# A change to a kernel

A Trainium2 kernel in Tile. Each change is traced through the code before it is run; then its result is given, and at the end why.

## The kernel

This version passes the check below.

~~~python
from contextlib import ExitStack
import concourse.bass as bass
import concourse.tile as tile
from concourse import mybir
from concourse.masks import make_identity
from concourse._compat import with_exitstack
FP = mybir.dt.float32
AF = mybir.ActivationFunctionType
ALU = mybir.AluOpType
AX = mybir.AxisListType
PSUM = bass.MemoryType.PSUM
DRAM = bass.MemoryType.DRAM
@with_exitstack
def kernel_body(
    ctx: ExitStack,
    tc: tile.TileContext,
    x: bass.AP,
    norm_scale: bass.AP,
    in_w: bass.AP,
    in_b: bass.AP,
    conv_w: bass.AP,
    conv_b: bass.AP,
    xproj_w: bass.AP,
    dt_w: bass.AP,
    dt_b: bass.AP,
    A_log: bass.AP,
    D: bass.AP,
    out_w: bass.AP,
    out_b: bass.AP,
    W_uv: bass.AP,
    b_uv: bass.AP,
    gamma: bass.AP,
    beta: bass.AP,
    W_out: bass.AP,
    b_out: bass.AP,
    router_w: bass.AP,
    w_gate: bass.AP,
    w_up: bass.AP,
    w_down: bass.AP,
    out: bass.AP,
):
    nc = tc.nc
    P = 128
    B, T, H = x.shape
    I = out_w.shape[0]
    N = A_log.shape[1]
    R = dt_w.shape[0]
    K = conv_w.shape[0]
    E, _, F = w_gate.shape
    NI = I // P
    GB = 2
    G = GB * T
    NG = B // GB
    NT = G // P
    NC = 2
    XW = R + 2 * N
    FC = [(f, min(P, F - f)) for f in range(0, F, P)]
    NF = len(FC)
    NK = E * NF
    LEAD = 4
    SE = W_out.shape[0]
    NE = SE // P
    LN_EPS = 1e-5
    RMS_EPS = 1e-6
    const = ctx.enter_context(tc.tile_pool(name="const", bufs=1))
    resid = ctx.enter_context(tc.tile_pool(name="resid", bufs=NG))
    norm = ctx.enter_context(tc.tile_pool(name="norm", bufs=1))
    mam = ctx.enter_context(tc.tile_pool(name="mam", bufs=1))
    scan = ctx.enter_context(tc.tile_pool(name="scan", bufs=2))
    ffn = ctx.enter_context(tc.tile_pool(name="ffn", bufs=2))
    small = ctx.enter_context(tc.tile_pool(name="small", bufs=2))
    att = ctx.enter_context(tc.tile_pool(name="att", bufs=1))
    dram = ctx.enter_context(tc.tile_pool(name="dram", bufs=2, space=DRAM))
    ps_m = ctx.enter_context(tc.tile_pool(name="ps_m", bufs=1, space=PSUM))
    ps_lane = [
        ctx.enter_context(tc.tile_pool(name=f"ps_lane{i}", bufs=2, space=PSUM)) for i in range(2)
    ]
    def load_x(g):
        t = resid.tile([P, NT, H], FP, tag="x", name=f"x_{g}")
        nc.sync.dma_start(
            t, x[g * GB : (g + 1) * GB].rearrange("b (c p) h -> p (b c) h", p=P)
        )
        return t
    xs = [load_x(0)]
    rows = {}
    vecs = const.tile([32, P], FP, name="vecs")
    nc.vector.memset(vecs, 0.0)
    nrow = 0
    for name, src in (
        ("norm_scale", norm_scale.rearrange("(c p) -> c p", p=P)),
        ("in_b", in_b.rearrange("(c p) -> c p", p=P)),
        ("conv_w", conv_w.rearrange("k (c p) -> (k c) p", p=P)),
        ("conv_b", conv_b.rearrange("(c p) -> c p", p=P)),
        ("dt_b", dt_b.rearrange("(c p) -> c p", p=P)),
        ("D", D.rearrange("(c p) -> c p", p=P)),
        ("b_uv", b_uv.rearrange("(c p) -> c p", p=P)),
        ("gamma", gamma),
        ("beta", beta),
        ("out_b", out_b.rearrange("(c p) -> c p", p=P)),
        ("b_out", b_out.rearrange("(c p) -> c p", p=P)),
    ):
        n = src.shape[0]
        nc.scalar.dma_start(vecs[nrow : nrow + n, :], src)
        rows[name] = nrow
        nrow += n
    in_w_sb = const.tile([P, in_w.shape[1]], FP, name="in_w_sb")
    nc.sync.dma_start(in_w_sb, in_w)
    xproj_sb = const.tile([P, NI, XW], FP, name="xproj_sb")
    nc.scalar.dma_start(xproj_sb, xproj_w.rearrange("(c p) w -> p c w", p=P))
    dt_w_sb = const.tile([R, I], FP, name="dt_w_sb")
    nc.scalar.dma_start(dt_w_sb, dt_w)
    a_sb = const.tile([P, NI, N], FP, name="a_sb")
    nc.sync.dma_start(a_sb, A_log.rearrange("(c p) n -> p c n", p=P))
    out_w_sb = const.tile([P, NI, H], FP, name="out_w_sb")
    nc.sync.dma_start(out_w_sb, out_w.rearrange("(c p) h -> p c h", p=P))
    xs += [load_x(g) for g in range(1, NG)]
    router_sb = const.tile([P, E], FP, name="router_sb")
    nc.gpsimd.dma_start(router_sb, router_w)
    wg_sb = const.tile([P, E, F], FP, name="wg_sb")
    wu_sb = const.tile([P, E, F], FP, name="wu_sb")
    wd_sb = const.tile([P, E, len(FC), H], FP, name="wd_sb")
    for h0 in range(0, E, E // 2):
        es = slice(h0, h0 + E // 2)
        nc.gpsimd.dma_start(wg_sb[:, es, :], w_gate[es].rearrange("e h f -> h e f"))
        nc.gpsimd.dma_start(wu_sb[:, es, :], w_up[es].rearrange("e h f -> h e f"))
        for j, (f0, fn) in enumerate(FC):
            nc.gpsimd.dma_start(
                wd_sb[:fn, es, j, :],
                w_down[es, f0 : f0 + fn, :].rearrange("e f h -> f e h"),
            )
    wuv_sb = const.tile([P, W_uv.shape[1]], FP, name="wuv_sb")
    nc.gpsimd.dma_start(wuv_sb, W_uv)
    wout_sb = const.tile([P, NE, H], FP, name="wout_sb")
    nc.gpsimd.dma_start(wout_sb, W_out.rearrange("(c p) h -> p c h", p=P))
    b_v_row = const.tile([1, SE], FP, name="b_v_row")
    nc.gpsimd.dma_start(
        b_v_row, b_uv[SE : 2 * SE].rearrange("(o h) -> o h", o=1)
    )
    ident = const.tile([P, P], FP, name="ident")
    make_identity(nc, ident)
    ones_row = const.tile([1, P], FP, name="ones_row")
    nc.vector.memset(ones_row, 1.0)
    half = const.tile([P, NT], FP, name="half")
    nc.vector.memset(half, -0.5)
    decay = [const.tile([P, NC, GB, T], FP, name=f"decay{i}") for i in range(3)]
    for t in decay:
        nc.vector.memset(t[:, :, :, 0:1], 0.0)
    zero = const.tile([P, 1], FP, name="zero")
    nc.vector.memset(zero, 0.0)
    rank = const.tile([P, NT, E], FP, name="rank")
    for e in range(E):
        nc.vector.memset(rank[:, :, e : e + 1], float(E - e))
    one = const.tile([P, 1], FP, name="one")
    nc.vector.memset(one, 1.0)
    m_turn = [0]
    def m_bank(shape, name):
        m_turn[0] ^= 1
        return ps_m.tile(shape, FP, tag=f"y{m_turn[0]}", name=name)
    class Lane:
        def __init__(self, key, bank):
            self.key, self.bank = key, bank
        def tile(self, pool, shape, tag, name, **kw):
            return pool.tile(shape, FP, tag=f"{tag}{self.key}", name=name, **kw)
    def lane_bank(lanes):
        i = [0]
        def bank(shape, name):
            i[0] += 1
            return ps_lane[lanes[i[0] % len(lanes)]].tile(shape, FP, tag="gu", name=name)
        return bank
    cols_ps = m_bank([P, 512], "cols_ps")
    nc.tensor.transpose(cols_ps[:, :32], vecs, ident[:32, :32])
    cols = const.tile([P, 32], FP, name="cols")
    nc.vector.tensor_copy(cols, cols_ps[:, :32])
    def col(name, i=0):
        r = rows[name] + i
        return cols[:, r : r + 1]
    q_gb = const.tile([P, 2], FP, name="q_gb")
    nc.vector.tensor_scalar_mul(q_gb[:, 0:1], col("gamma", 0), 1.0 / T)
    nc.vector.tensor_scalar_mul(q_gb[:, 1:2], col("beta", 0), 1.0 / T)
    nc.scalar.activation(a_sb, a_sb, AF.Exp, bias=zero)
    nc.vector.tensor_scalar_mul(a_sb, a_sb, -1.0)
    turn = [0]
    STOP = object()
    def layernorm(xg, name, lane, rms=False):
        st = lane.tile(small, [P, NT, nc.vector.BN_STATS_DIM], "st", name=f"st_{name}")
        mv = lane.tile(small, [P, NT, nc.vector.BN_AGGR_DIM], "mv", name=f"mv_{name}")
        for t in range(NT):
            nc.vector.bn_stats(st[:, t, :], xg[:, t, :])
            nc.vector.bn_aggr(mv[:, t, :], st[:, t, :])
        rstd = lane.tile(small, [P, NT], "rstd", name=f"rstd_{name}")
        nc.gpsimd.tensor_scalar(rstd, mv[:, :, 1], LN_EPS, None, ALU.add)
        nc.gpsimd.tensor_tensor(rstd, rstd, half, ALU.pow)
        if rms:
            rr = lane.tile(small, [P, NT], "rr", name=f"rr_{name}")
            nc.gpsimd.tensor_tensor(rr, rstd, rstd, ALU.mult)
            nc.gpsimd.tensor_tensor(rr, rr, mv[:, :, 1], ALU.mult)
            nc.gpsimd.tensor_scalar(rr, rr, RMS_EPS, None, ALU.add)
            nc.gpsimd.tensor_tensor(rr, rr, half, ALU.pow)
            nc.gpsimd.tensor_tensor(rstd, rstd, rr, ALU.mult)
        xn = lane.tile(norm, [P, NT, H], "xn", name=f"xn_{name}")
        for t in range(NT):
            nc.vector.tensor_scalar(
                xn[:, t, :], xg[:, t, :], mv[:, t, 0:1], rstd[:, t : t + 1],
                ALU.subtract, ALU.mult,
            )
        return xn
    def transposed(xn, name, lane, scale=None):
        ps = lane.bank([P, NT, P], f"tp_{name}")
        for t in range(NT):
            nc.tensor.transpose(ps[:, t, :], xn[:, t, :], ident)
        xT = lane.tile(norm, [P, G], "xT", name=f"xT_{name}")
        flat = ps.rearrange("p t q -> p (t q)")
        if scale is None:
            nc.scalar.copy(xT, flat)
        else:
            nc.scalar.mul(xT, flat, scale)
        return xT
    def add_back(xg, psT, name, lane, bias=None):
        oT = lane.tile(norm, [P, G], "oT", name=f"oT_{name}")
        if bias is None:
            nc.scalar.copy(oT, psT)
        else:
            nc.scalar.activation(oT, psT, AF.Identity, bias=bias)
        ps = lane.bank([P, NT, H], f"ot_{name}")
        for t in range(NT):
            nc.tensor.transpose(ps[:, t, :], oT[:, t * P : (t + 1) * P], ident)
        nc.vector.tensor_add(xg, xg, ps)
    def project_back(xg, srcT, w_sb, bias, name, lane):
        ps = lane.bank([P, G], f"pb_{name}")
        for c in range(len(srcT)):
            nc.tensor.matmul(
                ps, lhsT=w_sb[:, c, :], rhs=srcT[c], start=(c == 0), stop=(c == len(srcT) - 1)
            )
        add_back(xg, ps, name, lane, bias)
    lane_m = Lane("m", m_bank)
    def mamba(g):
        xg = xs[g]
        xT = transposed(
            layernorm(xg, f"m{g}", lane_m, rms=True), f"m{g}", lane_m, scale=col("norm_scale")
        )
        yield
        h = []
        for c in range(NI):
            ps = m_bank([P, G], f"hid_{g}_{c}")
            nc.tensor.matmul(ps, lhsT=in_w_sb[:, c * P : (c + 1) * P], rhs=xT, start=True, stop=True)
            hp = mam.tile([P, GB, K - 1 + T], FP, tag="hp", name=f"hp_{g}_{c}")
            nc.gpsimd.memset(hp[:, :, 0 : K - 1], 0.0)
            nc.scalar.activation(
                hp[:, :, K - 1 :], ps.rearrange("p (b t) -> p b t", b=GB),
                AF.Identity, bias=col("in_b", c),
            )
            cv = mam.tile([P, GB, T], FP, tag="ex", name=f"cv_{g}_{c}")
            nc.vector.tensor_scalar_mul(cv, hp[:, :, 0:T], col("conv_w", c))
            for k in range(1, K):
                nc.vector.scalar_tensor_tensor(
                    cv, hp[:, :, k : k + T], col("conv_w", k * NI + c), cv,
                    ALU.mult, ALU.add,
                )
            hc = mam.tile([P, G], FP, tag=f"h{c}", name=f"h_{g}_{c}")
            nc.scalar.activation(
                hc, cv.rearrange("p b t -> p (b t)"), AF.Silu, bias=col("conv_b", c)
            )
            h.append(hc)
            yield
        gate = []
        for c in range(NI):
            ps = m_bank([P, G], f"gat_{g}_{c}")
            w0 = I + c * P
            nc.tensor.matmul(ps, lhsT=in_w_sb[:, w0 : w0 + P], rhs=xT, start=True, stop=True)
            gc = mam.tile([P, G], FP, tag=f"g{c}", name=f"g_{g}_{c}")
            nc.scalar.activation(gc, ps, AF.Silu, bias=col("in_b", NI + c))
            gate.append(gc)
        ps = m_bank([P, G], f"xpj_{g}")
        for c in range(NI):
            nc.tensor.matmul(ps[:XW, :], lhsT=xproj_sb[:, c, :], rhs=h[c], start=(c == 0), stop=(c == NI - 1))
        xpj = mam.tile([XW, G], FP, tag="xpj", name=f"xpj_sb_{g}")
        nc.scalar.copy(xpj, ps[:XW, :])
        bc = dram.tile([2 * N, G], FP, tag="bc", name=f"bc_{g}")
        nc.sync.dma_start(bc, xpj[R:XW, :])
        yield
        delta, du = [], []
        for c in range(NI):
            ps = m_bank([P, G], f"dt_{g}_{c}")
            nc.tensor.matmul(ps, lhsT=dt_w_sb[:, c * P : (c + 1) * P], rhs=xpj[:R, :], start=True, stop=True)
            dl = mam.tile([P, G], FP, tag=f"dl{c}", name=f"dl_{g}_{c}")
            ex = mam.tile([P, G], FP, tag="ex", name=f"ex_{g}_{c}")
            ww = mam.tile([P, G], FP, tag="ww", name=f"ww_{g}_{c}")
            nc.scalar.activation(ex, ps, AF.Abs, bias=col("dt_b", c))
            nc.scalar.activation(dl, ps, AF.Relu, bias=col("dt_b", c))
            nc.scalar.activation(ex, ex, AF.Exp, bias=zero, scale=-1.0)
            nc.scalar.activation(ww, ex, AF.Identity, bias=one)
            nc.vector.scalar_tensor_tensor(ex, ww, 1.0, ex, ALU.subtract, ALU.subtract)
            nc.scalar.activation(ww, ww, AF.Ln, bias=zero)
            nc.vector.tensor_sub(ww, ww, ex)
            nc.vector.tensor_add(dl, dl, ww)
            dc = mam.tile([P, G], FP, tag=f"du{c}", name=f"du_{g}_{c}")
            nc.vector.tensor_mul(dc, dl, h[c])
            delta.append(dl)
            du.append(dc)
            yield
        ys = [ps_m.tile([P, G], FP, tag=f"y{c}", name=f"y_{g}_{c}") for c in range(NI)]
        for q in range(N // NC):
            bt = scan.tile([P, NC, G], FP, tag="bt", name=f"bt_{g}_{q}")
            ct = scan.tile([P, NC, G], FP, tag="ct", name=f"ct_{g}_{q}")
            n0 = q * NC
            nc.sync.dma_start(bt, bc[n0 : n0 + NC, :].partition_broadcast(P))
            nc.sync.dma_start(ct, bc[N + n0 : N + n0 + NC, :].partition_broadcast(P))
            for c in range(NI):
                da = decay[turn[0] % len(decay)]
                turn[0] += 1
                for n in range(NC):
                    nc.scalar.activation(
                        da[:, n, :, 1:], delta[c].rearrange("p (b t) -> p b t", b=GB)[:, :, 1:],
                        AF.Exp, bias=zero, scale=a_sb[:, c, n0 + n : n0 + n + 1],
                    )
                st = scan.tile([P, NC, G], FP, tag="st", name=f"st_{g}_{q}_{c}")
                nc.vector.tensor_mul(
                    st, bt, du[c].unsqueeze(1).to_broadcast([P, NC, G])
                )
                flat = st.rearrange("p n t -> p (n t)")
                nc.vector.tensor_tensor_scan(
                    flat, da.rearrange("p n b t -> p (n b t)"), flat, 0.0, ALU.mult, ALU.add
                )
                nc.vector.tensor_mul(st, st, ct)
                nc.vector.tensor_add(st[:, 0, :], st[:, 0, :], st[:, 1, :])
                nc.tensor.matmul(
                    ys[c], lhsT=ident, rhs=st[:, 0, :], start=(n0 == 0), stop=(n0 + NC == N)
                )
                yield
        for c in range(NI):
            nc.vector.scalar_tensor_tensor(du[c], h[c], col("D", c), ys[c], ALU.mult, ALU.add)
            nc.vector.tensor_mul(du[c], du[c], gate[c])
        project_back(xg, du, out_w_sb, col("out_b"), f"m{g}", lane_m)
        yield
    def moe(g, which, lane):
        nm = f"{which}{g}"
        xg = xs[g]
        xT = transposed(layernorm(xg, nm, lane), nm, lane)
        lg = lane.bank([P, NT, E], f"lg_{nm}")
        for t in range(NT):
            nc.tensor.matmul(
                lg[:, t, :], lhsT=xT[:, t * P : (t + 1) * P], rhs=router_sb,
                start=True, stop=True,
            )
        def stile(tag, wide=True):
            shape = [P, NT, E] if wide else [P, NT]
            return lane.tile(small, shape, tag, name=f"{tag}_{nm}")
        def wide(t):
            return t.unsqueeze(2).to_broadcast([P, NT, E])
        pr = stile("pr")
        mx = stile("mx", False)
        nc.vector.tensor_reduce(mx, lg, AX.X, ALU.max)
        nc.vector.tensor_tensor(pr, lg, wide(mx), ALU.subtract)
        nc.scalar.activation(pr, pr, AF.Exp, bias=zero)
        def pick(p, tag):
            top, oh = stile(f"top{tag}", False), stile(f"oh{tag}")
            first = stile("first", False)
            nc.vector.tensor_reduce(top, p, AX.X, ALU.max)
            nc.vector.tensor_tensor(oh, p, wide(top), ALU.is_equal)
            nc.vector.tensor_mul(oh, oh, rank)
            nc.vector.tensor_reduce(first, oh, AX.X, ALU.max)
            nc.vector.tensor_tensor(oh, oh, wide(first), ALU.is_equal)
            return oh
        oh1 = pick(pr, "1")
        rest_pr = stile("rest")
        nc.vector.scalar_tensor_tensor(rest_pr, oh1, -4.0, pr, ALU.mult, ALU.add)
        oh2 = pick(rest_pr, "2")
        nc.vector.tensor_add(oh1, oh1, oh2)
        nc.vector.tensor_mul(pr, pr, oh1)
        nc.vector.tensor_reduce(mx, pr, AX.X, ALU.add)
        nc.vector.reciprocal(mx, mx)
        we = lane.tile(small, [P, E, NT], "we", name=f"we_{nm}")
        nc.vector.tensor_mul(we.rearrange("p e t -> p t e"), pr, wide(mx))
        weT_ps = lane.bank([E * NT, P], f"weT_ps_{nm}")
        nc.tensor.transpose(weT_ps, we.rearrange("p e t -> p (e t)"), ident)
        weT = lane.tile(small, [E * NT, P], "weT", name=f"weT_{nm}")
        nc.scalar.copy(weT, weT_ps)
        wrow = lane.tile(dram, [E, G], "wrow", name=f"wrow_{nm}")
        nc.gpsimd.dma_start(wrow.rearrange("e (t p) -> (e t) p", p=P), weT)
        def gate(i):
            e, j = divmod(i, NF)
            f0, fn = FC[j]
            gp = lane.bank([P, G], f"gp_{nm}_{e}_{j}")
            nc.tensor.matmul(gp[:fn, :], lhsT=wg_sb[:, e, f0 : f0 + fn], rhs=xT, start=True, stop=True)
            sg = lane.tile(ffn, [P, G], "sg", name=f"sg_{nm}_{e}_{j}", bufs=LEAD + 2)
            nc.scalar.activation(sg[:fn, :], gp[:fn, :], AF.Silu, bias=zero[:fn, :])
            return sg
        wx = {}
        def weighted(e):
            wb = lane.tile(ffn, [P, 2, G], "wb", name=f"wb_{nm}_{e}")
            nc.gpsimd.dma_start(wb, wrow[e : e + 2, :].partition_broadcast(P))
            nc.vector.tensor_mul(wb, wb, xT.unsqueeze(1).to_broadcast([P, 2, G]))
            wx[e] = wx[e + 1] = wb
        def up(i, sg):
            e, j = divmod(i, NF)
            f0, fn = FC[j]
            if j == 0 and e % 2 == 0:
                weighted(e)
            ps = lane.bank([P, G], f"up_{nm}_{e}_{j}")
            nc.tensor.matmul(
                ps[:fn, :], lhsT=wu_sb[:, e, f0 : f0 + fn], rhs=wx[e][:, e % 2, :], start=True, stop=True
            )
            it = lane.tile(ffn, [P, G], "it", name=f"it_{nm}_{e}_{j}", bufs=4)
            nc.vector.tensor_mul(it[:fn, :], ps[:fn, :], sg[:fn, :])
            return it
        dn = ps_lane[g % 2].tile([P, G], FP, tag="dn", name=f"dn_{nm}", bufs=1)
        def down(i, it):
            e, j = divmod(i, NF)
            fn = FC[j][1]
            nc.tensor.matmul(
                dn, lhsT=wd_sb[:fn, e, j, :], rhs=it[:fn, :], start=(i == 0), stop=(i == NK - 1)
            )
        sgs = {i: gate(i) for i in range(LEAD)}
        yield
        its = {}
        for i in range(NK):
            if i + LEAD < NK:
                sgs[i + LEAD] = gate(i + LEAD)
            its[i] = up(i, sgs.pop(i))
            if i >= NF:
                down(i - NF, its.pop(i - NF))
            if i % NF == NF - 1:
                yield
        for i in range(NK - NF, NK):
            down(i, its.pop(i))
        add_back(xg, dn, nm, lane)
        yield
    def attention(g, lane):
        xg = xs[g]
        xT = transposed(layernorm(xg, f"a{g}", lane), f"a{g}", lane)
        uT = []
        for c in range(NE):
            ps = lane.bank([P, G], f"u_{g}_{c}")
            nc.tensor.matmul(ps, lhsT=wuv_sb[:, c * P : (c + 1) * P], rhs=xT, start=True, stop=True)
            u = att.tile([P, G], FP, tag=f"u{c}", name=f"uT_{g}_{c}")
            nc.scalar.activation(u, ps, AF.Silu, bias=col("b_uv", c))
            uT.append(u)
        ps = lane.bank([P, G], f"base_{g}")
        nc.tensor.matmul(ps, lhsT=wuv_sb[:, 2 * SE : 2 * SE + P], rhs=xT, start=True, stop=True)
        base = att.tile([P, G], FP, tag="base", name=f"baseT_{g}")
        nc.scalar.activation(base, ps, AF.Silu, bias=col("b_uv", 2 * NE))
        qT = att.tile([P, G], FP, tag="q", name=f"qT_{g}")
        nc.vector.tensor_scalar(qT, base, q_gb[:, 0:1], q_gb[:, 1:2], ALU.mult, ALU.add)
        kT = att.tile([P, G], FP, tag="k", name=f"kT_{g}")
        nc.vector.tensor_scalar(kT, base, col("gamma", 1), col("beta", 1), ALU.mult, ALU.add)
        v = att.tile([P, NT, SE], FP, tag="v", name=f"v_{g}")
        for t0 in range(0, NT, 2):
            ps = lane.bank([P, 2, SE], f"v_{g}_{t0}")
            for i in range(2):
                t = t0 + i
                nc.tensor.matmul(ps[:, i, :], lhsT=ones_row, rhs=b_v_row, start=True, stop=False)
                nc.tensor.matmul(
                    ps[:, i, :], lhsT=xT[:, t * P : (t + 1) * P], rhs=wuv_sb[:, SE : 2 * SE],
                    start=False, stop=True,
                )
            nc.scalar.activation(v[:, t0 : t0 + 2, :], ps, AF.Silu, bias=zero)
        yield
        MC = T // P
        for b in range(GB):
            s = slice(b * T, (b + 1) * T)
            ps = lane.bank([P, MC, T], f"sc_{g}_{b}")
            for m in range(MC):
                k0 = b * T + m * P
                nc.tensor.matmul(ps[:, m, :], lhsT=kT[:, k0 : k0 + P], rhs=qT[:, s], start=True, stop=True)
            sq = att.tile([P, MC, T], FP, tag="base", name=f"sq_{g}_{b}")
            nc.scalar.activation(sq, ps, AF.Relu, bias=zero)
            nc.vector.tensor_mul(sq, sq, sq)
            ps = lane.bank([P, NE, T], f"av_{g}_{b}")
            for c in range(NE):
                for m in range(MC):
                    nc.tensor.matmul(
                        ps[:, c, :], lhsT=v[:, b * MC + m, c * P : (c + 1) * P], rhs=sq[:, m, :],
                        start=(m == 0), stop=(m == MC - 1),
                    )
            for c in range(NE):
                nc.vector.tensor_mul(uT[c][:, s], uT[c][:, s], ps[:, c, :])
            yield
        project_back(xg, uT, wout_sb, col("b_out"), f"a{g}", lane)
        yield
    def rest(g):
        own = Lane(g % 2, lane_bank([g % 2]))
        both = Lane(g % 2, lane_bank([0, 1]))
        yield from moe(g, "p", both if g == 0 else own)
        yield from attention(g, own)
        yield from moe(g, "r", both if g == NG - 1 else own)
        nc.sync.dma_start(
            out[g * GB : (g + 1) * GB].rearrange("b (c p) h -> p (b c) h", p=P), xs[g]
        )
        yield
    MAMBA, REST = 2 + 2 * NI + NI * N // NC + 1, 2 * (2 + E) + 4 + GB
    lanes = []
    for g in range(NG):
        lanes.append([mamba(g), g - 1.01, 1.0 / MAMBA])
        lanes.append([rest(g), float(g), 2.0 / REST])
    while lanes:
        lane = min(lanes, key=lambda l: (l[1], -l[2]))
        lane[1] += lane[2]
        if next(lane[0], STOP) is STOP:
            lanes.remove(lane)
_INS = [
    'L0_attn_a_x', 'L0_attn_a_norm_scale', 'L0_attn_a_in_w', 'L0_attn_a_in_b',
    'L0_attn_a_conv_w', 'L0_attn_a_conv_b', 'L0_attn_a_xproj_w', 'L0_attn_a_dt_w',
    'L0_attn_a_dt_b', 'L0_attn_a_A_log', 'L0_attn_a_D', 'L0_attn_a_out_w',
    'L0_attn_a_out_b', 'L0_attn_b_W_uv', 'L0_attn_b_b_uv', 'L0_attn_b_gamma',
    'L0_attn_b_beta', 'L0_attn_b_W_out', 'L0_attn_b_b_out', 'L0_ffn_router_w',
    'L0_ffn_w_gate', 'L0_ffn_w_up', 'L0_ffn_w_down',
]
_OUTS = [((8, 256, 128), 'float32')]
def kernel(**inputs):
    import numpy as _np
    import concourse.bacc as _bacc
    import concourse.tile as _tile
    from concourse import mybir as _mybir
    from concourse.bass_utils import run_bass_kernel_spmd as _run
    nc = _bacc.Bacc("TRN2", target_bir_lowering=False, num_devices=1)
    arrays, args = {}, []
    for name in _INS:
        a = _np.ascontiguousarray(inputs[name])
        arrays[f"in_{name}_dram"] = a
        args.append(nc.dram_tensor(f"in_{name}_dram", a.shape, _mybir.dt.from_np(a.dtype), kind="ExternalInput").ap())
    for i, (shape, dtype) in enumerate(_OUTS):
        dt = _mybir.dt.from_np(_np.dtype(dtype))
        args.append(nc.dram_tensor(f"out_{i}_dram", shape, dt, kind="ExternalOutput").ap())
    with _tile.TileContext(nc) as tc:
        kernel_body(tc, *args)
    r = _run(nc, [arrays], core_ids=[0])
    got = tuple(r.results[0][f"out_{i}_dram"] for i in range(len(_OUTS)))
    return got[0]
~~~

## The check

Each version is built for the chip and then run in the instruction-level simulator with its race detector on. The run must end, and the outputs must be finite and agree with the reference within bounds. A version can fail by a data race, a semaphore race, a deadlock, NaN or inf, wrong values, a read of memory that it has not written, or a refusal by the build. The simulator fills memory that was never written with NaN and refuses most reads of bytes that still belong to an earlier tile. Tile gives a tile its slot at its first write; tiles of one tag take their slots in the order in which the code first writes them, while other ready work may be reordered; a deadlock over slots is found when the kernel is built. The race detector takes semaphore waits and drains, with what follows from them, as order. Queue order serves between TensorE's matmuls and transposes, except in the row-tile case below; on another engine it does not order a compute instruction's write after an earlier compute instruction's read, whatever the distance. It also counts as data races, when nothing orders them, two engines on one PSUM bank and 32-partition quadrant, reads included; two matmuls from different row tiles of one tiling mode into one bank and quadrant; and two Pool instructions in which different Q7 cores both read or both write the same 16 partitions, the cores being counted from each operand's start partition. A wait on an engine's compute instruction covers its earlier compute instructions. Most reads of SBUF or PSUM bytes last written under another tensor's name are refused, padding included.

## Change 1, to the kernel above

~~~diff
--- before.py
+++ after.py
@@ -48,22 +48,24 @@
     K = conv_w.shape[0]
     E, _, F = w_gate.shape
     NI = I // P
-    GB = 2
-    G = GB * T
-    NG = B // GB
-    NT = G // P
-    NC = 2
+    SIZES = [1] + [2] * ((B - 2) // 2) + [1]
+    NG = len(SIZES)
+    GB_MAX = max(SIZES)
+    G_MAX = GB_MAX * T
+    NT_MAX = G_MAX // P
+    CHUNK = 4
     XW = R + 2 * N
     FC = [(f, min(P, F - f)) for f in range(0, F, P)]
     NF = len(FC)
     NK = E * NF
+    AHEAD = 0.1
     LEAD = 4
     SE = W_out.shape[0]
     NE = SE // P
     LN_EPS = 1e-5
     RMS_EPS = 1e-6
     const = ctx.enter_context(tc.tile_pool(name="const", bufs=1))
-    resid = ctx.enter_context(tc.tile_pool(name="resid", bufs=NG))
+    resid = ctx.enter_context(tc.tile_pool(name="resid", bufs=1))
     norm = ctx.enter_context(tc.tile_pool(name="norm", bufs=1))
     mam = ctx.enter_context(tc.tile_pool(name="mam", bufs=1))
     scan = ctx.enter_context(tc.tile_pool(name="scan", bufs=2))
@@ -75,11 +77,12 @@
     ps_lane = [
         ctx.enter_context(tc.tile_pool(name=f"ps_lane{i}", bufs=2, space=PSUM)) for i in range(2)
     ]
+    def batches(t, g):
+        b0 = sum(SIZES[:g])
+        return t[b0 : b0 + SIZES[g]].rearrange("b (c p) h -> p (b c) h", p=P)
     def load_x(g):
-        t = resid.tile([P, NT, H], FP, tag="x", name=f"x_{g}")
-        nc.sync.dma_start(
-            t, x[g * GB : (g + 1) * GB].rearrange("b (c p) h -> p (b c) h", p=P)
-        )
+        t = resid.tile([P, SIZES[g] * T // P, H], FP, tag=f"x{g}", name=f"x_{g}")
+        nc.sync.dma_start(t, batches(x, g))
         return t
     xs = [load_x(0)]
     rows = {}
@@ -140,14 +143,14 @@
     make_identity(nc, ident)
     ones_row = const.tile([1, P], FP, name="ones_row")
     nc.vector.memset(ones_row, 1.0)
-    half = const.tile([P, NT], FP, name="half")
+    half = const.tile([P, NT_MAX], FP, name="half")
     nc.vector.memset(half, -0.5)
-    decay = [const.tile([P, NC, GB, T], FP, name=f"decay{i}") for i in range(3)]
+    decay = [const.tile([P, CHUNK, T], FP, name=f"decay{i}") for i in range(3)]
     for t in decay:
-        nc.vector.memset(t[:, :, :, 0:1], 0.0)
+        nc.vector.memset(t[:, :, 0:1], 0.0)
     zero = const.tile([P, 1], FP, name="zero")
     nc.vector.memset(zero, 0.0)
-    rank = const.tile([P, NT, E], FP, name="rank")
+    rank = const.tile([P, NT_MAX, E], FP, name="rank")
     for e in range(E):
         nc.vector.memset(rank[:, :, e : e + 1], float(E - e))
     one = const.tile([P, 1], FP, name="one")
@@ -182,6 +185,7 @@
     turn = [0]
     STOP = object()
     def layernorm(xg, name, lane, rms=False):
+        NT = xg.shape[1]
         st = lane.tile(small, [P, NT, nc.vector.BN_STATS_DIM], "st", name=f"st_{name}")
         mv = lane.tile(small, [P, NT, nc.vector.BN_AGGR_DIM], "mv", name=f"mv_{name}")
         for t in range(NT):
@@ -189,13 +193,13 @@
             nc.vector.bn_aggr(mv[:, t, :], st[:, t, :])
         rstd = lane.tile(small, [P, NT], "rstd", name=f"rstd_{name}")
         nc.gpsimd.tensor_scalar(rstd, mv[:, :, 1], LN_EPS, None, ALU.add)
-        nc.gpsimd.tensor_tensor(rstd, rstd, half, ALU.pow)
+        nc.gpsimd.tensor_tensor(rstd, rstd, half[:, 0:NT], ALU.pow)
         if rms:
             rr = lane.tile(small, [P, NT], "rr", name=f"rr_{name}")
             nc.gpsimd.tensor_tensor(rr, rstd, rstd, ALU.mult)
             nc.gpsimd.tensor_tensor(rr, rr, mv[:, :, 1], ALU.mult)
             nc.gpsimd.tensor_scalar(rr, rr, RMS_EPS, None, ALU.add)
-            nc.gpsimd.tensor_tensor(rr, rr, half, ALU.pow)
+            nc.gpsimd.tensor_tensor(rr, rr, half[:, 0:NT], ALU.pow)
             nc.gpsimd.tensor_tensor(rstd, rstd, rr, ALU.mult)
         xn = lane.tile(norm, [P, NT, H], "xn", name=f"xn_{name}")
         for t in range(NT):
@@ -205,10 +209,11 @@
             )
         return xn
     def transposed(xn, name, lane, scale=None):
+        NT = xn.shape[1]
         ps = lane.bank([P, NT, P], f"tp_{name}")
         for t in range(NT):
             nc.tensor.transpose(ps[:, t, :], xn[:, t, :], ident)
-        xT = lane.tile(norm, [P, G], "xT", name=f"xT_{name}")
+        xT = lane.tile(norm, [P, NT * P], "xT", name=f"xT_{name}")
         flat = ps.rearrange("p t q -> p (t q)")
         if scale is None:
             nc.scalar.copy(xT, flat)
@@ -216,17 +221,19 @@
             nc.scalar.mul(xT, flat, scale)
         return xT
     def add_back(xg, psT, name, lane, bias=None):
-        oT = lane.tile(norm, [P, G], "oT", name=f"oT_{name}")
+        NT = xg.shape[1]
+        oT = lane.tile(norm, [P, NT, P], "xn", name=f"oT_{name}")
+        flat = oT.rearrange("p t q -> p (t q)")
         if bias is None:
-            nc.scalar.copy(oT, psT)
+            nc.scalar.copy(flat, psT)
         else:
-            nc.scalar.activation(oT, psT, AF.Identity, bias=bias)
+            nc.scalar.activation(flat, psT, AF.Identity, bias=bias)
         ps = lane.bank([P, NT, H], f"ot_{name}")
         for t in range(NT):
-            nc.tensor.transpose(ps[:, t, :], oT[:, t * P : (t + 1) * P], ident)
+            nc.tensor.transpose(ps[:, t, :], oT[:, t, :], ident)
         nc.vector.tensor_add(xg, xg, ps)
     def project_back(xg, srcT, w_sb, bias, name, lane):
-        ps = lane.bank([P, G], f"pb_{name}")
+        ps = lane.bank([P, xg.shape[1] * P], f"pb_{name}")
         for c in range(len(srcT)):
             nc.tensor.matmul(
                 ps, lhsT=w_sb[:, c, :], rhs=srcT[c], start=(c == 0), stop=(c == len(srcT) - 1)
@@ -235,6 +242,9 @@
     lane_m = Lane("m", m_bank)
     def mamba(g):
         xg = xs[g]
+        GB = SIZES[g]
+        G = GB * T
+        NC = CHUNK // GB
         xT = transposed(
             layernorm(xg, f"m{g}", lane_m, rms=True), f"m{g}", lane_m, scale=col("norm_scale")
         )
@@ -306,7 +316,7 @@
             nc.sync.dma_start(bt, bc[n0 : n0 + NC, :].partition_broadcast(P))
             nc.sync.dma_start(ct, bc[N + n0 : N + n0 + NC, :].partition_broadcast(P))
             for c in range(NI):
-                da = decay[turn[0] % len(decay)]
+                da = decay[turn[0] % len(decay)].rearrange("p (n b) t -> p n b t", b=GB)
                 turn[0] += 1
                 for n in range(NC):
                     nc.scalar.activation(
@@ -322,10 +332,15 @@
                     flat, da.rearrange("p n b t -> p (n b t)"), flat, 0.0, ALU.mult, ALU.add
                 )
                 nc.vector.tensor_mul(st, st, ct)
-                nc.vector.tensor_add(st[:, 0, :], st[:, 0, :], st[:, 1, :])
-                nc.tensor.matmul(
-                    ys[c], lhsT=ident, rhs=st[:, 0, :], start=(n0 == 0), stop=(n0 + NC == N)
-                )
+                terms = NC
+                if g > 0:
+                    terms //= 2
+                    nc.vector.tensor_add(st[:, :terms, :], st[:, :terms, :], st[:, terms:, :])
+                for n in range(terms):
+                    nc.tensor.matmul(
+                        ys[c], lhsT=ident, rhs=st[:, n, :],
+                        start=(n0 + n == 0), stop=(n0 + NC == N and n == terms - 1),
+                    )
                 yield
         for c in range(NI):
             nc.vector.scalar_tensor_tensor(du[c], h[c], col("D", c), ys[c], ALU.mult, ALU.add)
@@ -335,8 +350,12 @@
     def moe(g, which, lane):
         nm = f"{which}{g}"
         xg = xs[g]
+        NT = SIZES[g] * T // P
+        G = NT * P
         xT = transposed(layernorm(xg, nm, lane), nm, lane)
-        lg = lane.bank([P, NT, E], f"lg_{nm}")
+        def sum_bank(shape, name):
+            return ps_lane[g % 2].tile(shape, FP, tag="dn", name=name, bufs=1)
+        lg = sum_bank([P, NT, E], f"lg_{nm}")
         for t in range(NT):
             nc.tensor.matmul(
                 lg[:, t, :], lhsT=xT[:, t * P : (t + 1) * P], rhs=router_sb,
@@ -352,12 +371,22 @@
         nc.vector.tensor_reduce(mx, lg, AX.X, ALU.max)
         nc.vector.tensor_tensor(pr, lg, wide(mx), ALU.subtract)
         nc.scalar.activation(pr, pr, AF.Exp, bias=zero)
+        yield
+        def gate(i):
+            e, j = divmod(i, NF)
+            f0, fn = FC[j]
+            gp = lane.bank([P, G], f"gp_{nm}_{e}_{j}")
+            nc.tensor.matmul(gp[:fn, :], lhsT=wg_sb[:, e, f0 : f0 + fn], rhs=xT, start=True, stop=True)
+            sg = lane.tile(ffn, [P, G], "sg", name=f"sg_{nm}_{e}_{j}", bufs=LEAD + 2)
+            nc.scalar.activation(sg[:fn, :], gp[:fn, :], AF.Silu, bias=zero[:fn, :])
+            return sg
+        sgs = {i: gate(i) for i in range(LEAD)}
         def pick(p, tag):
             top, oh = stile(f"top{tag}", False), stile(f"oh{tag}")
             first = stile("first", False)
             nc.vector.tensor_reduce(top, p, AX.X, ALU.max)
             nc.vector.tensor_tensor(oh, p, wide(top), ALU.is_equal)
-            nc.vector.tensor_mul(oh, oh, rank)
+            nc.vector.tensor_mul(oh, oh, rank[:, 0:NT, :])
             nc.vector.tensor_reduce(first, oh, AX.X, ALU.max)
             nc.vector.tensor_tensor(oh, oh, wide(first), ALU.is_equal)
             return oh
@@ -371,20 +400,13 @@
         nc.vector.reciprocal(mx, mx)
         we = lane.tile(small, [P, E, NT], "we", name=f"we_{nm}")
         nc.vector.tensor_mul(we.rearrange("p e t -> p t e"), pr, wide(mx))
-        weT_ps = lane.bank([E * NT, P], f"weT_ps_{nm}")
+        weT_ps = sum_bank([E * NT, P], f"weT_ps_{nm}")
         nc.tensor.transpose(weT_ps, we.rearrange("p e t -> p (e t)"), ident)
         weT = lane.tile(small, [E * NT, P], "weT", name=f"weT_{nm}")
         nc.scalar.copy(weT, weT_ps)
         wrow = lane.tile(dram, [E, G], "wrow", name=f"wrow_{nm}")
         nc.gpsimd.dma_start(wrow.rearrange("e (t p) -> (e t) p", p=P), weT)
-        def gate(i):
-            e, j = divmod(i, NF)
-            f0, fn = FC[j]
-            gp = lane.bank([P, G], f"gp_{nm}_{e}_{j}")
-            nc.tensor.matmul(gp[:fn, :], lhsT=wg_sb[:, e, f0 : f0 + fn], rhs=xT, start=True, stop=True)
-            sg = lane.tile(ffn, [P, G], "sg", name=f"sg_{nm}_{e}_{j}", bufs=LEAD + 2)
-            nc.scalar.activation(sg[:fn, :], gp[:fn, :], AF.Silu, bias=zero[:fn, :])
-            return sg
+        yield
         wx = {}
         def weighted(e):
             wb = lane.tile(ffn, [P, 2, G], "wb", name=f"wb_{nm}_{e}")
@@ -403,15 +425,13 @@
             it = lane.tile(ffn, [P, G], "it", name=f"it_{nm}_{e}_{j}", bufs=4)
             nc.vector.tensor_mul(it[:fn, :], ps[:fn, :], sg[:fn, :])
             return it
-        dn = ps_lane[g % 2].tile([P, G], FP, tag="dn", name=f"dn_{nm}", bufs=1)
+        dn = sum_bank([P, G], f"dn_{nm}")
         def down(i, it):
             e, j = divmod(i, NF)
             fn = FC[j][1]
             nc.tensor.matmul(
                 dn, lhsT=wd_sb[:fn, e, j, :], rhs=it[:fn, :], start=(i == 0), stop=(i == NK - 1)
             )
-        sgs = {i: gate(i) for i in range(LEAD)}
-        yield
         its = {}
         for i in range(NK):
             if i + LEAD < NK:
@@ -423,10 +443,14 @@
                 yield
         for i in range(NK - NF, NK):
             down(i, its.pop(i))
+        yield
         add_back(xg, dn, nm, lane)
         yield
     def attention(g, lane):
         xg = xs[g]
+        GB = SIZES[g]
+        G = GB * T
+        NT = G // P
         xT = transposed(layernorm(xg, f"a{g}", lane), f"a{g}", lane)
         uT = []
         for c in range(NE):
@@ -483,19 +507,22 @@
         yield from moe(g, "p", both if g == 0 else own)
         yield from attention(g, own)
         yield from moe(g, "r", both if g == NG - 1 else own)
-        nc.sync.dma_start(
-            out[g * GB : (g + 1) * GB].rearrange("b (c p) h -> p (b c) h", p=P), xs[g]
-        )
-        yield
-    MAMBA, REST = 2 + 2 * NI + NI * N // NC + 1, 2 * (2 + E) + 4 + GB
-    lanes = []
-    for g in range(NG):
-        lanes.append([mamba(g), g - 1.01, 1.0 / MAMBA])
-        lanes.append([rest(g), float(g), 2.0 / REST])
+        nc.sync.dma_start(batches(out, g), xs[g])
+        yield
+    lanes, clock = [], -1.0
+    for g, n in enumerate(SIZES):
+        chunks = NI * n * N // CHUNK
+        lanes.append(["m", g, mamba(g), clock - AHEAD * (g > 0), float(n) / (3 + 2 * NI + chunks)])
+        clock += n
+        lanes.append([g % 2, g, rest(g), clock, 2.0 * n / (2 * (4 + E) + 4 + n)])
     while lanes:
-        lane = min(lanes, key=lambda l: (l[1], -l[2]))
-        lane[1] += lane[2]
-        if next(lane[0], STOP) is STOP:
+        ready = [
+            l for l in lanes
+            if not any((o[0] == l[0] and o[1] < l[1]) or (o[1] == l[1] and o[0] == "m" != l[0]) for o in lanes)
+        ]
+        lane = min(ready, key=lambda l: l[3])
+        lane[3] += lane[4]
+        if next(lane[2], STOP) is STOP:
             lanes.remove(lane)
 _INS = [
     'L0_attn_a_x', 'L0_attn_a_norm_scale', 'L0_attn_a_in_w', 'L0_attn_a_in_b',
~~~

### Trace

**Step 1. The hunks in order.**
- Constants: with B=8, T=256, `SIZES` = [1,2,2,2,1], NG=5, NT_MAX=4, `CHUNK`=4.
- `resid`: bufs=1, tags `x0`..`x4`; `batches` slices x and out.
- `half`, `rank` sized NT_MAX and sliced; `decay` becomes [P,4,T].
- `layernorm`, `transposed`, `project_back`: NT taken from the argument.
- `add_back`: `oT` moves from tag `oT` to tag `xn` in `norm` (bufs=1).
- `mamba`: per-group GB, G, NC; new view of `da`; new matmul count and flags into `ys`.
- `moe`: `lg` and `weT_ps` move to tag `dn` (bufs=1); the four lead gates move before `pick`; new yields.
- `attention`: per-group sizes.
- Trace scheduler: new clocks and a `ready` rule.

**Step 2. Are all batches covered?** b0 runs 0, 1, 3, 5, 7 with sizes 1, 2, 2, 2, 1, so batches 0 to 7 are each loaded and stored once. The x tiles hold 2+4+4+4+2 = 16 rows of 512 B, 8 KiB, as before.

**Step 3. Space.** `decay` is 4×256×4 = 4 KiB each, as was [2,2,256]. `bt`, `ct`, `st` are NC×G = 4×256 or 2×512, 4 KiB both ways. The three `oT` tags vanish, so SBUF use falls. PSUM: `y0`, `y1`, and per lane pool two `gu` plus one `dn`: 2+3+3 = 8 banks. `lg`, `weT_ps` and `dn` are each at most 2 KiB, so no bank is added.

**Step 4. Does the scan still reset at each sequence?** For GB=1, `da` is [P,4,1,256]; for GB=2, [P,2,2,256]. Row index is n·GB+b, matching `st` flattened as (n, b·T+t). The activation writes `da[:, n, :, 1:]` only, so column 0 of all four rows keeps the zero from `memset(t[:, :, 0:1], 0.0)`. Every element the scan reads is written, and the state restarts at each row.

**Step 5. The sums into `ys`.** N comes from the input shape, which is not printed; N=16 is taken for the numbers.
- g=0: NC=4, terms=4, q=0..3. `start` holds only at n0=0, n=0; `stop` at n0=12, n=3. Sixteen terms are summed.
- g=1..3: NC=2, terms=1, `st[:, :1] + st[:, 1:]`, start at n0=0, stop at n0=14. Same as before.
- g=4: NC=4, terms=2, rows 0,1 += rows 2,3; two matmuls per chunk; stop at n0=12, n=1.

`ys[0]` and `ys[1]` are separate tiles under tags `y0`, `y1`. The Trainium skill, "PSUM — Partial Sum Buffer", warns that a first-flagged matmul clears the written-bits of the whole bank; each group here owns its bank and carries one such flag. The add's output equals its first input exactly, and the second input is disjoint from it.

**Step 6. Can `oT` under `xn` deadlock?** With one slot, `oT` needs the lane's last `xn` released. That tile is read only by the transposes in `transposed`, long before. The next `xn` of the same lane key waits on the transposes of `oT`, traced earlier. `oT` is fully written through `flat` before `oT[:, t, :]` is read, so no stale byte is touched.

**Step 7. The `dn` tag, three tiles in turn.** `lg` is read by `tensor_reduce(mx, lg, ...)` and the subtract, then is free. Its NT matmuls each carry start and stop on disjoint columns; clearing bits leaves data, and nothing accumulates. `weT_ps` is written after `we`, which depends on those reads, and is read by `nc.scalar.copy(weT, weT_ps)`. `dn` is first written by `down(0)`, downstream of `weT` through `wrow` and `wb`, and freed by the copy in `add_back`. The chain points forward only. Only groups of parity g%2 use that pool's `dn`, and step 8 tests whether two such groups interleave.

**Step 8. The `ready` rule.** A lane is held while a lane of the same key and lower g remains. The second clause parses as `o[0] == "m" and "m" != l[0]`, so `rest(g)` is held until `mamba(g)` is removed. Hence `rest(g)` reads `xs[g]` only after the mamba add is traced, mambas are traced serially, and `rest(2)` follows `rest(0)` whole. The lowest-g mamba, or else the lowest-g rest, is always ready, so `min` never sees an empty list. Single-slot tags keyed by lane (`xT0`, `xn1`, `dn`) therefore never see two groups at once.

**Step 9. Do two attentions interleave on the shared `att` tags?** `u0`, `q`, `k`, `v`, `base` have one slot and no lane key, and they stay live across yields. If attention(g+1) began before attention(g) reached `project_back`, its `u0` write would wait on that projection while holding `gu` banks; this is the deadlock risk. E is not printed; E=8, NI=2 are taken.

`moe` yields 1+1+E+1+1 = 12 = 4+E times. Attention yields 2+n, so its calls have indices 12 to 13+n. The true total is 26+n+1 yields plus the STOP call, 28+n, which agrees with `2*(4+E)+4+n`.
- rest0: start 0, step 2/29; attention at 0.83 to 0.97.
- rest1: start 2, step 4/30; attention 3.6 to 4.0.
- rest2: start 4; attention 5.6 to 6.0.
- rest3: start 6; attention 7.6 to 8.0.
- rest4: start 7, step 2/29; attention 7.83 to 7.97.

The last two overlap on the clock, so the gating decides.

**Step 10. The overlap of rest3 and rest4.** mamba4 starts at 6−0.1 = 5.9 with step 1/(3+4+8) = 1/15; its STOP falls near 6.9. rest2 ends near 7.87: its calls run at 4+k·0.1333, the last at k=29, 7.867. rest4 shares key 0, so it is held until that call. By then rest3 has run k=12 (7.6) and k=13 (7.733). Its k=14 lies at 6+14·0.1333 = 7.867, level with rest2's last call up to rounding. Once rest2 is removed, rest4 at clock 7 is the minimum and runs its calls below 7.867: k=0..12, since 12·0.069 = 0.828. Call 12 is the first part of attention(4). rest3's `project_back` is k=15, at 8.0, still untraced. The overlap is real in trace order.

**Step 11. Does it close a cycle?** Attention(4) uses `own`, pool `ps_lane[0]`; attention(3) uses `ps_lane[1]`. The tiles `uT_4_*` wait for the release of `uT_3_*`, read by rest3's projection. That projection needs `gu` of pool 1 and the tags `xn1`, plus `sq_3_1` under tag `base` if k=14 is not yet traced. `moe(4,"p")` uses `own` and yields all its banks by `add_back`; `both` is used only later in `moe(4,"r")`: k=15 of rest4 lies at 8.03, so wholly after 8.0.

The tag `base` remains. If rest3's k=14 comes after rest4's k=12, `baseT_4` is written before `sq_3_1` in code order. `baseT_4` is freed by `qT_4` and `kT_4`, which need the slots of `qT_3`, `kT_3`. Those are read by the `sc_3_1` matmuls, which need only a pool-1 bank, so they free. `baseT_4` also needs a pool-0 bank: `u_4_0` and `u_4_1` (NE=2, from [P,2,SE] filling 2 KiB) take both and are freed only by activations writing `uT_4_0`, `uT_4_1`. Those wait for `uT_3`, which waits for `sq_3_1`, which waits behind `baseT_4`. That is a cycle.

If k=14 is traced first, no cycle of this form arises: `baseT_4` follows `sq_3_1`. On an exact tie `min` picks rest2, listed earlier, and then rest4 at 7.0 precedes rest3. Only if rounding puts rest3's clock strictly lower does it go first. Both sums accumulate in the binade [4,8) with one spacing, so each addition adds the same rounded step r, slightly off 2/15: the clocks are 4+29r and 6+14r, compared through 15r against 2. In units of 2^-50, 2/15 is 2^51/15; 2^51 mod 15 = 8, so the fraction 8/15 rounds up and 15r > 2. rest3's clock is strictly lower, k=14 is traced first, and the cycle does not form.

**Step 12. What remains.** rest3's projection needs nothing held by rest4. It frees `uT_3`; `q`, `k`, `v` are freed by k=14. Ready work may be reordered, so the waiting `uT_4` writes block nothing needed.

**Step 13. Weighing.** No fault is certain. The riskiest access is attention(4) writing the `att` tags while attention(3) is unfinished; it is closed by `lane = min(ready, key=lambda l: l[3])` ordering `sq_3_1` before `baseT_4`, on assumed E=8. A deadlock is the first alternative. The forecast is a pass.

Verdict before the run: it passes the check (chance of passing: 62 in 100).

### Result

The version passed the check.

## Why change 1 passed

A near version deadlocked:

~~~text
DeadlockException: Deadlock detected!
Tile xT_p4_3662 (needed by I-3663, InstTensorCopy from kernel.py::219) is waiting for a slot of tag 'xT0' of pool 'norm' (bufs=1); all of that tag's slots are held by xT_r2_3129.
If the tiles on a line above must be live at the same time, raise bufs= for their tag or give some of them another tag.
  line 547, in kernel: with _tile.TileContext(nc) as tc:
~~~

From that version to this one:

~~~diff
--- before.py
+++ after.py
@@ -513,11 +513,15 @@
     for g, n in enumerate(SIZES):
         chunks = NI * n * N // CHUNK
-        lanes.append([mamba(g), clock - AHEAD * (g > 0), float(n) / (3 + 2 * NI + chunks)])
+        lanes.append(["m", g, mamba(g), clock - AHEAD * (g > 0), float(n) / (3 + 2 * NI + chunks)])
         clock += n
-        lanes.append([rest(g), clock, 2.0 * n / (2 * (4 + E) + 4 + n)])
+        lanes.append([g % 2, g, rest(g), clock, 2.0 * n / (2 * (4 + E) + 4 + n)])
     while lanes:
-        lane = min(lanes, key=lambda l: (l[1], -l[2]))
-        lane[1] += lane[2]
-        if next(lane[0], STOP) is STOP:
+        ready = [
+            l for l in lanes
+            if not any((o[0] == l[0] and o[1] < l[1]) or (o[1] == l[1] and o[0] == "m" != l[0]) for o in lanes)
+        ]
+        lane = min(ready, key=lambda l: l[3])
+        lane[3] += lane[4]
+        if next(lane[2], STOP) is STOP:
             lanes.remove(lane)
 _INS = [
~~~

The weak place is the set of single-slot tags keyed by `g % 2`, such as `xT0`, `xn0` and `dn`. With equal groups, the old clocks ended `rest(g)` one step before `rest(g+2)` began. With `SIZES` = [1,2,2,2,1], `rest(4)` starts at clock 7, while `rest(2)` starts at 4 and makes its last call near 7.87 (E=8 assumed).

The clause `o[0] == l[0] and o[1] < l[1]` in `ready` holds `rest(4)` until `rest(2)` is removed. Every reader of `xT_r2` is therefore traced before `xT_p4` is written.

The near version took `min` over all lanes. Its message shows `xT_p4_3662` waiting for the one `xT0` slot, held by `xT_r2_3129`. The message does not name the rest of the cycle. Likely the lead `gate(i)` tiles of group 4, which read `xT_p4`, came earlier in the `gu` tag of `ps_lane[0]` than group 2's remaining `gp` tiles, whose matmuls read `xT_r2`. With E=8 this order needs NF of 3 or more, and F is not printed. For any NF, `wb_p4_0` (clock 7.14), whose DMA depends on `xT_p4` through `wrow`, precedes `wb_r2_6` (clock 7.2) in tag `wb0`, and the multiply into `wb_r2_6` reads `xT_r2`. The deciding rule is the check's: tiles of one tag are first written in code order. The bufs=1 comes from the code and the message.

The unkeyed `att` tags still overlap between groups 3 and 4. Group 3's projection needs only pool 1's `gu` and `xn1`, which group 4's attention does not hold. The pass is a simulator result only.

On a chip. No chip run of this version is shown, and a pass in the simulator leaves that open.

The trace in hindsight. Step 8 decided it: `ready` keeps same-key groups apart, as the near run confirms. Step 13 ranked the `att` overlap above this.

- Step 9: "`base`... stay live across yields" is false for `base`. `baseT` and `sq` are last read before their next yield.
- Step 10: "k=0..12" is short. Since rest3's k=14 goes first (step 11, rounding recounted and right), rest4 runs k=0..14, up to 7.97, before rest3's projection at 8.0.

Steps 5 and 9 to 11 rested on guessed N=16, E=8, NI=2 and NE=2. The pass settles that the `att` overlap does not deadlock. The other order of the tie was not run.

To carry over. When group sizes or clocks change in code that interleaves generators while tracing, check that two groups sharing a single-slot tag cannot be traced at once, or that their overlap closes no cycle. For the tags keyed by lane, an explicit hold on the later group is what keeps two groups from being traced at once here, since the unequal sizes make the clocks overlap.
